# A change to a kernel

A Trainium2 kernel in raw Bass. Each change is traced through the code before it is run; then its result is given, and at the end why.

## The inputs

From the reference program:

~~~python
kernel_name = 'mk_recurrent_d2_jaxref_r8_946b6a'
~~~

The reference program's inputs, by name, type and shape:

~~~text
L0_attn_x: float32 [16, 256, 128]
L0_attn_Wq: float32 [128, 128]
L0_attn_Wk: float32 [128, 128]
L0_attn_Wv: float32 [128, 128]
L0_attn_Wu: float32 [128, 128]
L0_attn_bu: float32 [128]
L0_ffn_router_w: float32 [2, 8, 128]
L0_ffn_router_b: float32 [2, 8]
L0_ffn_expert_w: float32 [2, 8, 128, 128]
L0_ffn_expert_b: float32 [2, 8, 128]
L1_attn_W_K: float32 [128, 128]
L1_attn_W_V: float32 [128, 128]
L1_attn_W_Q: float32 [128, 128]
L1_attn_mem_W0: float32 [8, 32]
L1_attn_mem_W1: float32 [32, 8]
L1_attn_k_norm_w: float32 [8]
L1_attn_q_norm_w: float32 [8]
L1_attn_store_norm_w: float32 [128]
L1_attn_retrieve_norm_w: float32 [128]
L1_attn_alpha_w: float32 [128, 16]
L1_attn_alpha_b: float32 [16]
L1_attn_theta_w: float32 [128, 16]
L1_attn_theta_b: float32 [16]
L1_attn_eta_w: float32 [128, 16]
L1_attn_eta_b: float32 [16]
L1_ffn_shared_up: float32 [2, 64, 128]
L1_ffn_shared_down: float32 [2, 128, 64]
L1_ffn_routed_up: float32 [16, 64, 128]
L1_ffn_routed_down: float32 [16, 128, 64]
L1_ffn_router_w: float32 [16, 128]
~~~

## The kernel

This version passes the check below. Parts that the changes do not touch are left out, as marked.

~~~python
from contextlib import ExitStack
import concourse.bass as bass
from concourse import mybir
ALU = mybir.AluOpType
ACT = mybir.ActivationFunctionType
AX_X = mybir.AxisListType.X
F32 = mybir.dt.float32
F32R = mybir.dt.float32r
I32 = mybir.dt.int32
P = 128
B, S, D = 16, 256, 128
TT = S // P
NT = B * TT
# ... lines 14 to 20 left out
LN_EPS, RMS_EPS, PF_EPS = 1e-5, 1e-6, 1e-8
# ... lines 22 to 28 left out
T_Q, T_K, T_V, T_ROUTE, T_U, T_EXP, T_UP, T_DOWN, N_T = 0, 1, 2, 3, 4, 5, 21, 30, 39
# ... lines 30 to 32 left out
C_SELK = C_SELQ + 1
C_ONEK = C_SELK + 1
C_FILL0 = C_ONEK + 1
# ... lines 36 to 46 left out
N_C = C_HEAD + P
# ... lines 48 to 61 left out
        self.sem, self.per = sem, per
    def now(self, i, k=None):
        return max(1, i * self.per + self.per + (self.per if k is None else k))
    def before(self, i, k=None):
        return i * self.per + (self.per if k is None else k)
class Steps:
    def __init__(self, sem, per=0, turn=0):
        self.sem, self.per, self.turn, self.n = sem, per, turn, 0
    def one(self):
        self.n += 1
        return 1
    def value(self):
        return self.turn * self.per + self.n
    def end(self):
        assert self.n == self.per, (self.n, self.per)
def build(nc, consts, weights, vectors, L0_attn_x, out):
    ctx = ExitStack()
    with ctx:
        def sb(name, shape, dt=F32):
            return ctx.enter_context(nc.sbuf_tensor(name, shape, dt))
        def sem(name):
            return ctx.enter_context(nc.semaphore(name))
        cst = sb("cst", [P, N_C])
        ident = cst[:, C_ID:C_ID + P]
        ident_r = sb("ident_r", [P, P], F32R)
        wT = sb("wT", [P, N_T, P])
# ... lines 88 to 101 left out
        x_all = sb("x_all", [P, B, TT, D])
        stats = sb("stats", [P, NT, 6])
        mean = sb("mean", [P, NT])
        nrm = sb("nrm", [P, 2, NT])
        nrm_in = sb("nrm_in", [P, 2, NT])
        shift = sb("shift", [P, NT])
        nt0 = sb("nt0", [P, NT])
        nt1 = sb("nt1", [P, NT])
        newu = sb("newu", [P, 2 * NT])
        newt = sb("newt", [P, 2 * NT])
# ... lines 112 to 116 left out
        rest1 = sb("rest1", [P, TT, E1 + 8 - TOP1])
# ... lines 118 to 122 left out
        wk_rep = sb0("wk_rep", [P, NJ, P])
        wv_route = wT[:, T_V:T_ROUTE + 1, :].rearrange("p a n -> p (a n)")[:, 0:D + E0]
        exp_hi = sb0("exp_hi", [2 * E0, 2, D], F32R)
        exp_lo = sb0("exp_lo", [2 * E0, 2, D])
        exp_bs = sb0("exp_bs", [P, 2, D], F32R)
        maskT0 = sb0("maskT0", [P, 2, 2, S], F32R)
        xn = sb0("xn", [P, TT, D])
        xnT = sb0("xnT", [P, S])
        v1 = sb0("v1", [P, NV, TT * H, 32])
        work0 = sb0("work0", [P, TT, E0 + 8 - TOP0])
        find0 = sb0("find0", [P, TT, 8])
        rest0 = sb0("rest0", [P, TT, E0 + 8 - TOP0])
        psum = ctx.enter_context(nc.psum_tensor("psum", [P, 8, 512], F32))
        consts_in, weights_in, vec_in = sem("consts_in"), sem("weights_in"), sem("vec_in")
# ... lines 137 to 146 stand in the diff
                dve.wait_ge(chain.sem, done[k])
                dve.tensor_scalar(y.bitcast(I32), x.bitcast(I32), 1, None, ALU.logical_shift_right).then_inc(chain.sem, chain.one())
                done[k] = chain.value()
            for k, (y, x, t, u) in enumerate(roots):
                dve.wait_ge(chain.sem, done[k])
                dve.tensor_scalar(y.bitcast(I32), y.bitcast(I32), -1.0, RSQRT_MAGIC, ALU.mult, ALU.add).then_inc(chain.sem, chain.one())
                done[k] = chain.value()
            for cubic in (True, False):
                for k, (y, x, t, u) in enumerate(roots):
                    dve.wait_ge(chain.sem, done[k])
                    dve.tensor_tensor(t, y, y, ALU.mult).then_inc(chain.sem, chain.one())
                    done[k] = chain.value()
                for k, (y, x, t, u) in enumerate(roots):
                    dve.wait_ge(chain.sem, done[k])
                    if cubic:
                        dve.tensor_tensor(t, t, x, ALU.mult).then_inc(chain.sem, chain.one())
                    else:
                        dve.scalar_tensor_tensor(out=t, in0=t, scalar=-0.5, in1=x, op0=ALU.mult, op1=ALU.mult).then_inc(chain.sem, chain.one())
                    done[k] = chain.value()
                if cubic:
                    for k, (y, x, t, u) in enumerate(roots):
                        dve.wait_ge(chain.sem, done[k])
                        dve.tensor_scalar(u, t, 0.375, -1.25, ALU.mult, ALU.add).then_inc(chain.sem, chain.one())
                        done[k] = chain.value()
                    for k, (y, x, t, u) in enumerate(roots):
                        dve.wait_ge(chain.sem, done[k])
                        dve.tensor_tensor(t, t, u, ALU.mult).then_inc(chain.sem, chain.one())
                        done[k] = chain.value()
                for k, (y, x, t, u) in enumerate(roots):
                    dve.wait_ge(chain.sem, done[k])
                    dve.scalar_tensor_tensor(out=y, in0=t, scalar=1.875 if cubic else 1.5, in1=y, op0=ALU.add, op1=ALU.mult
# ... lines 178 to 217 stand in the diff
                xs = L0_attn_x.rearrange("b (t p) d -> p b t d", p=P)
                for q in range(XQ):
                    b0, b1 = q * (B // XQ), (q + 1) * (B // XQ)
                    sp.dma_start(x_all[:, b0:b1, :, :], xs[:, b0:b1, :, :]).then_inc(x_in[q], 16)
                    if q == 0:
                        sp.dma_start(wT[:, 0:T_U, :], weights[:, 0:T_U, :]).then_inc(weights_in, 16)
                sp.dma_start(wT[:, T_U:T_UP, :], weights[:, T_U:T_UP, :]).then_inc(weights_in, 16)
                sp.dma_start(wT[:, T_UP:N_T, :], weights[:, T_UP:N_T, :]).then_inc(late_in, 16)
            @block.gpsimd
            def _(pool):
                pool.memset(v1[:, :, :, :].rearrange("p b h c -> p (b h c)"), 0.0).then_inc(zeroed, 1)
                pool.memset(wq_rep[:, :, :], 0.0).then_inc(zeroed, 1)
                pool.memset(wk_rep[:, :, :], 0.0).then_inc(zeroed, 1)
                pool.wait_ge(zeroed, 3)
                pool.memset(v1[:, :, :, HD:HD + 1].rearrange("p b h c -> p (b h) c"), 1.0).then_inc(zeroed, 1)
            @block.scalar
            def _(act):
                act.dma_start(cst[:, 0:C_LATE], consts[:, 0:C_LATE]).then_inc(consts_in, 16)
# ... lines 236 to 241 stand in the diff
                pe.wait_ge(weights_in, 2 * 16)
# ... lines 243 to 252 stand in the diff
                    dve.tensor_copy(work[:, :, n:n + 8 - top_n], fillers).then_inc(ch.sem, ch.one())
                    dve.tensor_copy(find[:, :, top_n:8], fillers).then_inc(ch.sem, ch.one())
                dve.tensor_copy(ident_r[:, :], ident).then_inc(ch.sem, ch.one())
                for l in range(2):
                    dve.tensor_scalar(exp_bs[:, l, :], ident, 0.0, None, ALU.mult).then_inc(ch.sem, ch.one())
# ... lines 258 to 271 stand in the diff
                    for r, sign in enumerate(signs):
# ... lines 273 to 282 stand in the diff
            dve.tensor_scalar(maskT[:, :], cst[:, C_SEL1:C_SEL1 + S], 0.0, None, ALU.mult).then_inc(ch.sem, ch.one())
            for m, col in enumerate((0, 1, 0)):
                dve.tensor_scalar(w_pro[:, m * D:m * D + D], vec[:, V_PRO + m * D:V_PRO + m * D + D], norm_col[:, col:col + 1], None,
                                  ALU.mult).then_inc(ch.sem, ch.one())
            dve.tensor_scalar(w_pro[:, 3 * D:3 * D + 3 * H], vec[:, V_PRO + 3 * D:N_V], norm_col[:, 0:1], None, ALU.mult).then_inc(ch.sem, ch.one())
            dve.tensor_copy(w_pro[:, 3 * D + 3 * H:NPRO], wT[:, T_ROUTE, 2 * E0:2 * E0 + E1]).then_inc(ch.sem, ch.one())
        NMB = 2
        NQ = 3
        qhi, khi = sb0("qhi", [P, NJ, S], F32R), sb0("khi", [P, NJ, S], F32R)
# ... lines 292 to 345 left out
        rows_in = [[sem(f"rows_in{l}_{q}") for q in range(NMB)] for l in range(2)]
# ... lines 347 to 355 left out
        TURNS = range(-4, B + 3)
        def here(n):
            return 0 <= n < B
# ... lines 359 to 363 left out
        def choose(dve, chain, n, rounds, values, find, rest, taken):
            dve.wait_ge(chain.sem, chain.value())
            dve.sem_inc(choice_waits_met, 1)
# ... lines 367 to 371 left out
            dve.sem_inc(choice_waits_met, 1)
# ... lines 373 to 375 left out
        with nc.Block() as block:
            @block.tensor
            def _(pe):
                for sg in (xn_turned, v_made, qk_made, scores_made, max_turned, st_made, pv_made, o_turned, att_turned,
                           s_made, logits_made, *mask_turned, *chunk_used, *moe_made, g_turned):
                    pe.sem_inc(sg.sem, sg.per)
# ... lines 382 to 487 left out
                def experts(n, l, c):
# ... lines 489 to 501 left out
                    for e2 in range(2):
                        last = nc.tensor.matmul(pb[:, 0:S], wT[:, T_EXP + E0 * l + 2 * c + e2, :], xm[:, l, c % 2, e2, :],
                                                start=False, stop=(c == NCH - 1 and e2 == 1))
                    last.then_inc((chunk_used if c < NCH - 1 else moe_made)[l].sem, 1)
                def route_again(a):
# ... lines 507 to 509 left out
                    for t in range(TT):
                        last = nc.tensor.matmul(pb[:, t * E0:t * E0 + E0], yT[:, a % 2, t * P:t * P + P], wT[:, T_ROUTE, E0:2 * E0],
# ... lines 512 to 532 left out
                def unify(o):
# ... lines 534 to 536 left out
                    for t in range(TT):
                        last = nc.tensor.matmul(psum[:, 5, S + t * P:S + t * P + P], attT[:, t * P:t * P + P], wT[:, T_U, :],
# ... lines 539 to 571 left out
                    project_k(b, 6)
                    experts(e, 1, 3)
                    turn_maxima(a, 0)
                for i in TURNS:
                    turn(i)
            @block.scalar
            def _(act):
                for sg in (xn_ready, xnT_ready, v_ready, qk_high, probs_ready, o_copied, *maskT_ready, yT_ready, tanh_ready, attT_ready):
                    act.sem_inc(sg.sem, sg.per)
                act.wait_ge(dve_turn0, 1)
# ... lines 582 to 587 stand in the diff
                        ins = nc.scalar.activation(xn[:, t, :], x_all[:, b, t, :], ACT.Identity, bias=shift[:, k:k + 1],
                                                   scale=nrm[:, 0, k:k + 1])
                    ins.then_inc(xn_ready.sem, 1)
                def tokens_copy(b):
                    if not here(b):
                        return
                    act.wait_ge(xn_turned.sem, xn_turned.now(b))
                    act.wait_ge(chosen_x[0].sem, chosen_x[0].now(b - NXB))
                    act.wait_ge(v_made.sem, v_made.now(b - NXB))
                    act.wait_ge(qk_made.sem, qk_made.now(b - NXB))
# ... lines 598 to 606 left out
                def high_part(b, m):
# ... lines 608 to 614 left out
                    else:
                        nc.scalar.activation(khi[:, :, :], src, ACT.Identity, bias=cst[:, C_ONEK:C_ONEK + 1]
                                             ).then_inc(qk_high.sem, 1)
                def probs(e, u):
# ... lines 619 to 624 left out
                    nc.scalar.activation(pT[:, (NU * e + u) % NPT, :, :, :].rearrange("p g c n -> p g (c n)"), scr[:, 1, :, :],
                                         ACT.Exp).then_inc(probs_ready.sem, 1)
# ... lines 627 to 678 left out
                for i in TURNS:
                    turn(i)
            @block.sync
            def _(sp):
                written = Steps(rows_out)
                def spread(n, l):
                    if not here(n):
                        return
                    q = n % NMB
                    sp.wait_ge(maskT_ready[l].sem, maskT_ready[l].now(n))
                    sp.wait_ge(chosen_x[l].sem, chosen_x[l].now(n - NMB))
                    sp.dma_start(mask_rows[l, q], maskT0[0:E0, l, n % 2, :].bitcast(F32)).then_inc(rows_out, 16)
                    written.n += 16
                    sp.wait_ge(rows_out, written.value())
                    sp.dma_start(masks[:, l, q, :, :], mask_rows[l, q].partition_broadcast(P)).then_inc(rows_in[l][q], 16)
                def turn(i):
                    a, b = i + 1, i + 2
                    spread(b, 0)
                    spread(a, 1)
                for i in TURNS:
                    turn(i)
            @block.gpsimd
            def _(pool):
                for sg in (x_updated, *chosen_x):
                    pool.sem_inc(sg.sem, sg.per)
                def choose_tokens(n, l, c):
                    if not here(n):
                        return
                    q = n % NMB
                    src = yT[:, n % 2, :] if l else xnT2[:, n % NXB, :]
                    if c == 0:
                        pool.wait_ge(rows_in[l][q], 16 * (n // NMB + 1))
                        if l:
                            pool.wait_ge(yT_ready.sem, yT_ready.now(n))
                        else:
                            pool.wait_ge(xnT_ready.sem, xnT_ready.now(n))
                    if c >= 2:
                        pool.wait_ge(chunk_used[l].sem, chunk_used[l].now(n, c - 1))
                    else:
                        pool.wait_ge(moe_made[l].sem, moe_made[l].now(n - 1))
                    pool.tensor_tensor(xm[:, l, c % 2, :, :], masks[:, l, q, 2 * c:2 * c + 2, :],
                                       src.unsqueeze(1).to_broadcast([P, 2, S]), ALU.mult).then_inc(chosen_x[l].sem, 1)
                def update(o):
                    if not here(o):
                        return
                    pool.wait_ge(z_ready.sem, z_ready.now(o))
                    pool.tensor_tensor(x_all[:, o, :, :], x_all[:, o, :, :], zat[:, :, :], ALU.add).then_inc(x_updated.sem, 1)
                def turn(i):
                    n, e, a, b = i - 2, i, i + 1, i + 2
                    choose_tokens(a, 0, 1)
                    choose_tokens(a, 0, 2)
                    update(n)
                    choose_tokens(e, 1, 0)
                    choose_tokens(a, 0, 3)
                    choose_tokens(e, 1, 1)
                    choose_tokens(e, 1, 2)
                    choose_tokens(b, 0, 0)
                    choose_tokens(e, 1, 3)
                for i in TURNS:
                    turn(i)
            @block.vector
            def _(dve):
                for sg in (qk_ready, max_taken, max_placed, att_ready, router_read, logits_read, *mask_ready,
                           gT_ready, s_ready, z_ready):
                    dve.sem_inc(sg.sem, sg.per)
                ch, late, picks = Steps(dve_turn0), Steps(dve_late), [Steps(dve_route[l]) for l in range(2)]
                dve.tensor_scalar(mneg[:, :, :, :].rearrange("p t j c -> p (t j) c"), ident.unsqueeze(1).to_broadcast([P, TT * NJ, P]), 0.0, None, ALU.mult
                                  ).then_inc(ch.sem, ch.one())
                dve.wait_ge(ch.sem, ch.value())
                def pick(n, l, src, read):
                    dve.tensor_tensor(work0[:, :, 0:E0], src, rb_bc[:, l, :].unsqueeze(1).to_broadcast([P, TT, E0]),
                                      ALU.add).then_inc(read.sem, 1)
# ... lines 751 to 766 left out
                def strips(b, m):
# ... lines 768 to 773 left out
                    dve.scalar_tensor_tensor(out=st[:, b % NQ, :, :], in0=src, scalar=cst[:, sel:sel + 1], in1=hi[:, :, :].bitcast(F32),
                                             op0=ALU.mult, op1=ALU.add).then_inc(qk_ready.sem, 1)
# ... lines 776 to 784 left out
                def place_maxima(n, h):
# ... lines 786 to 790 left out
                    dve.tensor_tensor(q, pa.rearrange("p (j n) -> p j n", j=2), q.bitcast(F32), ALU.add).then_inc(max_placed.sem, 1)
                def attention(o):
# ... lines 793 to 796 left out
                    dve.reciprocal(rsum[:, :], oh[:, :, HD]).then_inc(ch.sem, ch.one())
                    dve.wait_ge(ch.sem, ch.value())
# ... lines 799 to 801 left out
                def gate(a):
# ... lines 803 to 806 left out
                    dve.scalar_tensor_tensor(out=gT0[:, a % 2, :], in0=th0[:, :], scalar=1.0, in1=pb[:, 0:S],
                                             op0=ALU.add, op1=ALU.mult).then_inc(gT_ready.sem, 1)
                def biased(o):
# ... lines 810 to 813 left out
                    dve.tensor_tensor(sat[:, :].rearrange("p (t d) -> p t d", t=TT), psum[:, 5, S:2 * S].rearrange("p (t d) -> p t d", t=TT),
                                      bu_bc[:, :].unsqueeze(1).to_broadcast([P, TT, D]), ALU.add).then_inc(s_ready.sem, 1)
# ... lines 816 to 823 left out
                def statistics(o):
# ... lines 825 to 827 left out
                    dve.sem_inc(choice_waits_met, 1)
                    for t in range(TT):
                        dve.bn_stats(stats[:, o * TT + t, :], x_all[:, o, t, :]).then_inc(stats_ready, 1)
                def turn(i):
# ... lines 832 to 840 left out
                    strips(b, 0)
                    statistics(m)
                    maximum(a, 5)
                    biased(o)
                    gated(o)
                    strips(b, 1)
                    maximum(a, 6)
                    gate(e)
                    place_maxima(a, 0)
# ... lines 850 to 865 stand in the diff
        R_KQ, R_Z, R_T, R_H = 0, 2 * TT * H, 3 * TT * H, 3 * TT * H + 1
        xn2 = sb("xn2", [P, 2, TT, D])
        xnTs = sb("xnTs", [P, NXT, S])
        pro = sb("pro", [P, 2, TT, 3 * D])
        sq = sb("sq", [P, TT, 2 * D])
        gl = sb("gl", [P, TT, 3 * H])
        th1 = sb("th1", [P, NTH, TT, 3 * H])
        thx = sb("thx", [P, TT, 2 * H, HD])
        ms = sb("ms", [P, NMS + TT * H])
# ... lines 875 to 957 left out
        TURNS1 = range(-7, B + 5)
# ... lines 959 to 963 left out
        with nc.Block() as block:
            @block.sync
            def _(sp):
                sp.wait_ge(zeros_set, 1)
                def set_weights(n):
                    if not here(n):
                        return
                    sp.wait_ge(qhid_made.sem, qhid_made.now(n - NWF))
                    sp.wait_ge(nw_turned.sem, nw_turned.now(n - NWF))
                    sp.dma_start(nwf[:, n % NWF, :], w_bd[:, :]).then_inc(defaults_set[n % NWF], 16)
                def set_output(n):
                    if not here(n):
                        return
                    sp.wait_ge(q_added.sem, q_added.now(n - NWF))
                    sp.wait_ge(zsq_ready.sem, zsq_ready.now(n - NWF))
                    sp.dma_start(hz[:, n % NWF, :, :], zeros[:, :, :]).then_inc(defaults_set[n % NWF], 16)
                def store(o):
                    if not here(o):
                        return
                    sp.wait_ge(y_ready.sem, y_ready.now(o))
                    sp.dma_start(out.rearrange("b (t p) d -> b p t d", p=P)[o], x_all[:, o, :, :]).then_inc(y_stored, 16)
                for i in TURNS1:
                    store(i - 2)
                    set_weights(i + 2)
                    set_output(i + 2)
                sp.wait_ge(y_stored, 16 * B)
            @block.gpsimd
            def _(pool):
                for sg in (weighted, thx_ready, kmv_ready, slope_ready, y_ready):
                    pool.sem_inc(sg.sem, sg.per)
                pool.memset(zeros[:, :, :], 0.0).then_inc(zeros_set, 1)
                def weigh_projections(f):
                    if not here(f):
                        return
                    pool.wait_ge(pro_ready.sem, pro_ready.now(f))
                    pool.wait_ge(kq_ready.sem, kq_ready.now(f - 2))
                    pool.tensor_tensor(prow[:, f % 2, :, :], pro[:, f % 2, :, 0:2 * D],
                                       knq_bc.unsqueeze(1).to_broadcast([P, TT, 2 * D]),
                                       ALU.mult).then_inc(weighted.sem, 1)
                def repeat_gates(g):
                    if not here(g):
                        return
                    pool.wait_ge(th1_ready.sem, th1_ready.now(g))
                    pool.wait_ge(gtotal_made.sem, gtotal_made.now(g - 1))
                    pool.tensor_copy(thx[:, :, :, :], th1[:, g % NTH, :, 0:2 * H].unsqueeze(3).to_broadcast([P, TT, 2 * H, HD])
                                     ).then_inc(thx_ready.sem, 1)
                def targets(k):
                    if not here(k):
                        return
                    pool.wait_ge(kq_ready.sem, kq_ready.now(k))
                    pool.wait_ge(dh_ready.sem, dh_ready.now(k - 2))
                    pool.tensor_tensor(kmv[:, k % 2, :, :], kq[:, k % NKQ, :, 0:D], pro[:, k % 2, :, 2 * D:3 * D], ALU.subtract
                                       ).then_inc(kmv_ready.sem, 1)
                def slopes(k, h):
                    if not here(k):
                        return
                    pool.wait_ge(bell_moved.sem, bell_moved.now(k))
                    pool.tensor_tensor(slope[:, k % 2, h, :, :], slope[:, k % 2, h, :, :], bell[:, h, :, :], ALU.add).then_inc(slope_ready.sem, 1)
                def update(o):
                    if not here(o):
                        return
                    pool.wait_ge(gate_read.sem, gate_read.now(o))
                    pool.tensor_tensor(x_all[:, o, :, :], x_all[:, o, :, :], y2[:, o % 2, :, :], ALU.add).then_inc(y_ready.sem, 1)
                def turn(i):
                    o, k, f = i - 1, i + 2, i + 3
                    weigh_projections(f)
                    update(o)
                    repeat_gates(k)
                    targets(f)
                    slopes(k, 1)
                    slopes(k, 0)
                for i in TURNS1:
                    turn(i)
            @block.tensor
            def _(pe):
                for sg in (xn1_turned, pro_made, up_made, kq_turned, khid_made, pre_made, h1T_made, h1_turned, gates_turned,
                           gates_spread, dh_turned, back_made, g1_made, g0_made, gtotal_made, nw_turned, qhid_made, h2T_made,
                           h2_turned, ffn_made, gf_turned):
                    pe.sem_inc(sg.sem, sg.per)
# ... lines 1043 to 1106 left out
                def up(k, m):
# ... lines 1108 to 1113 left out
                    for c in range(2 * m, min(2 * m + 2, NC1)):
                        last = nc.tensor.matmul(ph[:, m % 2, c % 2 * S:c % 2 * S + S], wT[:, T_UP + c, :], xnTs[:, k % NXT, :],
# ... lines 1116 to 1210 left out
                def total(g):
# ... lines 1212 to 1215 left out
                    for m, col in enumerate((C_MONE, C_ONE)):
                        for t in range(TT):
                            nc.tensor.matmul(pg[:, GS + m:GS + m + 1], thx[:, t, m * H:m * H + H, :].rearrange("p h d -> p (h d)"),
                                             cst[:, col:col + 1], start=(t == 0), stop=(t == TT - 1))
                    pe.wait_ge(gsum_ready.sem, gsum_ready.now(g))
                    nc.tensor.matmul(pg[:, GQ:GQ + 1], cst[:, C_HEAD:C_HEAD + P], gsum[:, :], start=True, stop=True
# ... lines 1222 to 1230 left out
                def down(g, c):
# ... lines 1232 to 1238 left out
                    last = nc.tensor.matmul(pf[:, 0:S], wT[:, T_DOWN + c, :], actT[:, g % 2, c, :], start=(c == 0), stop=(c == NC1 - 1))
# ... lines 1240 to 1278 left out
                    second_output(g)
                for i in TURNS1:
                    turn(i)
            @block.scalar
            def _(act):
                for sg in (xn1_ready, xn1T_ready, pro_ready, sq_ready, th1_ready, rex_ready, up_read, kqT_ready, khid_read, a1_ready,
                           h1T_copied, h1_ready, pre_squared, cdf_ready, bell_ready, gatesT_ready, dhT_ready, gsum_ready,
                           nwb_ready, nw1_ready, qhid_read, h2T_copied, h2_ready, zsq_ready, thf_ready):
                    act.sem_inc(sg.sem, sg.per)
# ... lines 1288 to 1293 stand in the diff
                        nc.scalar.activation(xn2[:, f % 2, t, :], x_all[:, f, t, :], ACT.Identity, scale=nrm[:, 0, m:m + 1],
                                             bias=shift[:, m:m + 1]).then_inc(xn1_ready.sem, 1)
                def tokens_copy(f):
                    if not here(f):
                        return
                    act.wait_ge(xn1_turned.sem, xn1_turned.now(f))
                    act.wait_ge(up_made.sem, up_made.now(f - NXT))
                    nc.scalar.activation(xnTs[:, f % NXT, :], pt[:, 0:S], ACT.Copy).then_inc(xn1T_ready.sem, 1)
                def scale_projections(f):
# ... lines 1303 to 1308 left out
                    for t in range(TT):
                        m = f * TT + t
                        nc.scalar.activation(pro[:, f % 2, t, :], ph[:, t, 0:3 * D], ACT.Copy, scale=nrm[:, 1, m:m + 1]
# ... lines 1312 to 1324 left out
                def router_exp(f):
# ... lines 1326 to 1329 left out
                    nc.scalar.activation(rex[:, :, :], rld[:, :, :], ACT.Exp).then_inc(rex_ready.sem, 1)
# ... lines 1331 to 1361 left out
                def bell_exp(k):
# ... lines 1363 to 1365 left out
                    nc.scalar.activation(bell[:, :, :, :], bell[:, :, :, :], ACT.Exp, scale=-0.5, bias=cst[:, C_LNPHI:C_LNPHI + 1]
# ... lines 1367 to 1483 left out
                    turn(i)
            @block.vector
            def _(dve):
                for sg in (pro_read, gl_ready, rld_ready, gates_ready, kq_squares, rooted, kq_ready, h_sums, bell_moved,
                           dh_ready, dh1_ready, gm_ready, sums_read, kp_ready, nw_ready, gated, hz_ready, z_squares, gT1_ready,
                           q_added, gate_read):
                    dve.sem_inc(sg.sem, sg.per)
                rt, pk = Steps(dve_root), Steps(dve_pick)
                def steps(sg, n):
# ... lines 1493 to 1498 stand in the diff
                    return ap.unsqueeze(2).to_broadcast([P, ap.shape[1], HD])
                def read_projections(f):
                    if not here(f):
                        return
                    dve.wait_ge(pro_made.sem, pro_made.now(f))
                    dve.wait_ge(pro_ready.sem, pro_ready.now(f))
                    dve.wait_ge(th1_ready.sem, th1_ready.now(f - 1))
                    for t in range(TT):
                        m = f * TT + t
                        dve.scalar_tensor_tensor(out=gl[:, t, :], in0=ph[:, t, 3 * D:3 * D + 3 * H], scalar=nrm[:, 1, m:m + 1],
                                                 in1=gate_b[:, :], op0=ALU.mult, op1=ALU.add).then_inc(gl_ready.sem, 1)
                    dve.tensor_copy(work1[:, :, 0:E1], ph[:, :, 3 * D + 3 * H:NPRO]).then_inc(pro_read.sem, 1)
                def pick(f):
# ... lines 1512 to 1515 left out
                    choose(dve, pk, E1, TOP1, work1, find1, rest1, TAKEN0)
                    dve.tensor_tensor(rld[:, :, :], work1[:, :, 0:E1], eight[:, :, 0:1].to_broadcast([P, TT, E1]), ALU.subtract
                                      ).then_inc(rld_ready.sem, 1)
                def gates(f):
# ... lines 1520 to 1523 left out
                    dve.tensor_reduce(rsm[:, :], rex[:, :, :], AX_X, ALU.add).then_inc(pk.sem, pk.one())
                    dve.scalar_tensor_tensor(out=prob[:, :, :], in0=rest1[:, :, 0:E1], scalar=TAKEN0, in1=rex[:, :, :],
                                             op0=ALU.is_equal, op1=ALU.mult).then_inc(pk.sem, pk.one())
                    dve.wait_ge(pk.sem, pk.value() - 1)
                    dve.reciprocal(rsm[:, :], rsm[:, :]).then_inc(pk.sem, pk.one())
# ... lines 1529 to 1534 left out
                    dve.tensor_tensor(mask1[:, f % 2, :, E1:2 * E1], prob[:, :, :], mask1[:, f % 2, :, 0:E1], ALU.subtract
                                      ).then_inc(gates_ready.sem, 1)
                def sum_squares(f):
# ... lines 1538 to 1541 left out
                    dve.tensor_reduce(ms[:, R_KQ:R_Z], sq[:, :, :].rearrange("p t (h d) -> p (t h) d", d=HD), AX_X, ALU.add
                                      ).then_inc(kq_squares.sem, 1)
                def roots(k):
                    if not 0 <= k < B + 3:
# ... lines 1546 to 1554 left out
                    dve.scalar_tensor_tensor(out=xr[:, :], in0=ms[:, 0:NMS], scalar=1.0 / HD, in1=cst[:, C_EPS:C_EPS + NMS],
                                             op0=ALU.mult, op1=ALU.add).then_inc(rt.sem, rt.one())
                    newton(dve, rt, (rinv[:, :], xr[:, :], scratch[:, :], scratch2[:, :]))
                    dve.sem_inc(rooted.sem, 1)
# ... lines 1559 to 1576 left out
                def first_sums(k):
# ... lines 1578 to 1584 left out
                    dve.tensor_reduce(ms[:, R_H:R_H + 2 * TT * H], hh[:, :, :, :].rearrange("p a t (h d) -> p (a t h) d", d=HD), AX_X, ALU.add
                                      ).then_inc(h_sums.sem, 1)
                def gradient(g):
# ... lines 1588 to 1594 left out
                    dve.scalar_tensor_tensor(out=cr[:, :, :], in0=th1[:, g % NTH, :, 2 * H:3 * H], scalar=1.0,
                                             in1=r.rearrange("p (t h) -> p t h", t=TT), op0=ALU.add, op1=ALU.mult).then_inc(gr.sem, gr.one())
                    dve.wait_ge(gr.sem, gr.value() - 1)
                    dve.tensor_tensor(wh[:, :], wh[:, :], ms[:, R_H + TT * H:R_H + 2 * TT * H], ALU.add).then_inc(gr.sem, gr.one())
# ... lines 1599 to 1602 left out
                    dve.scalar_tensor_tensor(out=wh[:, :], in0=wh[:, :], scalar=1.0, in1=r, op0=ALU.add, op1=ALU.mult
# ... lines 1604 to 1607 left out
                    dve.tensor_tensor(du[:, :, :], du[:, :, :], kmv[:, g % 2, :, :], ALU.add).then_inc(gr.sem, gr.one())
# ... lines 1609 to 1614 left out
                def hidden_gradient(g):
# ... lines 1616 to 1620 left out
                    dve.scalar_tensor_tensor(out=dh1[:, :, :, :], in0=slope[:, g % 2, :, :, :], scalar=1.0, in1=px,
                                             op0=ALU.add, op1=ALU.mult).then_inc(dh1_ready.sem, 1)
                def keep_blocks(g):
# ... lines 1624 to 1628 left out
                    dve.tensor_tensor(gm[:, g % 2, :], pg[:, 0:NW], cst[:, C_GM:C_GM + NW], ALU.mult).then_inc(gm_ready.sem, 1)
                def read_sums(g):
# ... lines 1631 to 1636 left out
                    dve.tensor_scalar(kp[:, g % 2, 0:2], pg[:, GS:GS + 2], 0.5 / S, 0.5, ALU.mult, ALU.add).then_inc(sums_read.sem, 1)
                    dve.wait_ge(sums_read.sem, sums_read.now(g))
                    dve.tensor_scalar(kp[:, g % 2, 2:3], kp[:, g % 2, 1:2], 0.0, None, ALU.mult).then_inc(kp_ready.sem, 1)
                def new_weights(n):
# ... lines 1641 to 1645 left out
                    dve.scalar_tensor_tensor(out=norm, in0=rinv[:, R_T:R_T + 1], scalar=xr[:, R_T:R_T + 1], in1=cst[:, C_TINY:C_TINY + 1],
                                             op0=ALU.mult, op1=ALU.add).then_inc(cl.sem, cl.one())
                    dve.wait_ge(cl.sem, cl.value())
                    dve.reciprocal(inv, norm).then_inc(cl.sem, cl.one())
# ... lines 1650 to 1653 left out
                    dve.scalar_tensor_tensor(out=nw[:, :], in0=gm[:, n % 2, :], scalar=factor, in1=nwb[:, :],
                                             op0=ALU.mult, op1=ALU.add).then_inc(cl.sem, cl.one())
# ... lines 1656 to 1659 left out
                    dve.sem_inc(choice_waits_met, 1)
# ... lines 1661 to 1667 left out
                def gate_output(g):
# ... lines 1669 to 1672 left out
                    dve.scalar_tensor_tensor(out=gT1[:, g % NGT, :], in0=thf[:, :], scalar=1.0, in1=pf[:, 0:S],
                                             op0=ALU.add, op1=ALU.mult).then_inc(gT1_ready.sem, 1)
                def finite(n):
# ... lines 1676 to 1682 left out
                    dve.sem_inc(choice_waits_met, 1)
                    dve.copy_predicated(hz[:, n % NWF, :, :], h2ok[:, :, :], h2[:, :, :]).then_inc(hz_ready.sem, 1)
                def second_sums(n):
# ... lines 1686 to 1689 left out
                    dve.tensor_reduce(ms[:, R_Z:R_T], heads(zsq[:, :, :]), AX_X, ALU.add).then_inc(z_squares.sem, 1)
                def add_queries(o):
# ... lines 1692 to 1699 left out
                    dve.tensor_tensor(y, y, kq[:, o % NKQ, :, D:2 * D], ALU.add).then_inc(q_added.sem, 1)
# ... lines 1701 to 1740 left out
def shape_constants():
# ... lines 1742 to 1747 left out
    c[:, C_ONEK] = p % 32 == 3 * HD
# ... lines 1749 to 1758 left out
    c[:, C_EPS:C_EPS + 2 * TT * H] = RMS_EPS
# ... lines 1760 to 1765 left out
def weight_tiles(a):
    import numpy as np
    w = np.zeros((P, N_T, P), np.float32)
    w[:, T_Q], w[:, T_K], w[:, T_V], w[:, T_U] = a["L0_attn_Wq"].T, a["L0_attn_Wk"].T, a["L0_attn_Wv"].T, a["L0_attn_Wu"].T
    w[:, T_ROUTE, 0:2 * E0] = a["L0_ffn_router_w"].reshape(2 * E0, D).T
    w[:, T_ROUTE, 2 * E0:2 * E0 + E1] = a["L1_ffn_router_w"].T
    w[:, T_EXP:T_UP] = a["L0_ffn_expert_w"].reshape(2 * E0, D, D).transpose(2, 0, 1)
    up = np.concatenate([a["L1_ffn_shared_up"], a["L1_ffn_routed_up"]])
    w[:, T_UP:T_DOWN] = up.reshape(NC1, 2 * FE, D).transpose(2, 0, 1)
# ... lines 1775 to 1798 left out
def kernel(**inputs):
# ... lines 1800 to 1805 left out
    arrays = {"consts": shape_constants(), "weights": weight_tiles(host), "vectors": vector_tiles(host),
              "in_L0_attn_x": host["L0_attn_x"]}
    args = [nc.dram_tensor(name, a.shape, _mybir.dt.from_np(a.dtype), kind="ExternalInput").ap() for name, a in arrays.items()]
    args.append(nc.dram_tensor("out", (B, S, D), F32, kind="ExternalOutput").ap())
# ... lines 1810 to 1812 left out
~~~

## The check

Each version is built for the chip and then run in the instruction-level simulator with its race detector on. The run must end, and the outputs must be finite and agree with the reference within bounds. A version can fail by a data race, a semaphore race, a deadlock, NaN or inf, wrong values, a read of memory that it has not written, or a refusal by the build. The simulator fills memory that was never written with NaN and refuses most reads of bytes that still belong to an earlier tile.

## Change 1, to the kernel above

~~~diff
--- before.py
+++ after.py
@@ -137,10 +137,11 @@
         late_in, x_in = sem("late_in"), [sem(f"x_in{q}") for q in range(4)]
         zeroed = sem("zeroed")
         dve_setup = sem("dve_setup")
-        stats_ready = sem("stats_ready")
+        stats_ready, rest_normed, late_normed = sem("stats_ready"), sem("rest_normed"), sem("late_normed")
         dve_mid = sem("dve_mid")
         layer0_done = sem("layer0_done")
         XQ = len(x_in)
+        BE = B - B // XQ
         def newton(dve, chain, *roots):
             done = [chain.value()] * len(roots)
             for k, (y, x, t, u) in enumerate(roots):
@@ -178,40 +179,41 @@
                                              ).then_inc(chain.sem, chain.one())
                     done[k] = chain.value()
             dve.wait_ge(chain.sem, chain.value())
-        def layer_stats(dve, chain, second):
-            me, mo = stats[:, :, 1], stats[:, :, 4]
-            dve.tensor_tensor(nt0[:, :], me, mo, ALU.add).then_inc(chain.sem, chain.one())
+        def layer_stats(dve, chain, second, b0, b1):
+            m = slice(b0 * TT, b1 * TT)
+            two_t, two_u = newt[:, :].rearrange("p (a n) -> p a n", a=2), newu[:, :].rearrange("p (a n) -> p a n", a=2)
+            me, mo = stats[:, m, 1], stats[:, m, 4]
+            dve.tensor_tensor(nt0[:, m], me, mo, ALU.add).then_inc(chain.sem, chain.one())
+            dve.tensor_tensor(nt1[:, m], me, mo, ALU.subtract).then_inc(chain.sem, chain.one())
             dve.wait_ge(chain.sem, chain.value())
-            dve.tensor_scalar(mean[:, :], nt0[:, :], 0.5, None, ALU.mult).then_inc(chain.sem, chain.one())
-            dve.tensor_tensor(nt1[:, :], me, mo, ALU.subtract).then_inc(chain.sem, chain.one())
-            dve.wait_ge(chain.sem, chain.value())
-            dve.scalar_tensor_tensor(out=nt1[:, :], in0=nt1[:, :], scalar=0.25, in1=nt1[:, :],
+            dve.tensor_scalar(mean[:, m], nt0[:, m], 0.5, None, ALU.mult).then_inc(chain.sem, chain.one())
+            dve.scalar_tensor_tensor(out=nt1[:, m], in0=nt1[:, m], scalar=0.25, in1=nt1[:, m],
                                      op0=ALU.mult, op1=ALU.mult).then_inc(chain.sem, chain.one())
             dve.wait_ge(chain.sem, chain.value())
-            dve.tensor_tensor(nt0[:, :], stats[:, :, 2], stats[:, :, 5], ALU.add).then_inc(chain.sem, chain.one())
+            dve.tensor_tensor(nt0[:, m], stats[:, m, 2], stats[:, m, 5], ALU.add).then_inc(chain.sem, chain.one())
             dve.wait_ge(chain.sem, chain.value())
-            dve.scalar_tensor_tensor(out=nt0[:, :], in0=nt0[:, :], scalar=1.0 / D, in1=nt1[:, :],
+            dve.scalar_tensor_tensor(out=nt0[:, m], in0=nt0[:, m], scalar=1.0 / D, in1=nt1[:, m],
                                      op0=ALU.mult, op1=ALU.add).then_inc(chain.sem, chain.one())
             dve.wait_ge(chain.sem, chain.value())
-            dve.tensor_scalar(nrm_in[:, 0, :], nt0[:, :], LN_EPS, None, ALU.add).then_inc(chain.sem, chain.one())
+            dve.tensor_scalar(nrm_in[:, 0, m], nt0[:, m], LN_EPS, None, ALU.add).then_inc(chain.sem, chain.one())
             dve.wait_ge(chain.sem, chain.value())
-            def shifts():
-                dve.scalar_tensor_tensor(out=shift[:, :], in0=mean[:, :], scalar=-1.0, in1=nrm[:, 0, :],
-                                         op0=ALU.mult, op1=ALU.mult).then_inc(chain.sem, chain.one())
+            if second:
+                dve.reciprocal(nt1[:, m], nrm_in[:, 0, m]).then_inc(chain.sem, chain.one())
                 dve.wait_ge(chain.sem, chain.value())
-            if not second:
-                newton(dve, chain, (nrm[:, 0, :], nrm_in[:, 0, :], newt[:, 0:NT], newu[:, 0:NT]))
-                shifts()
-                return
-            dve.reciprocal(nt1[:, :], nrm_in[:, 0, :]).then_inc(chain.sem, chain.one())
+                dve.tensor_tensor(nt1[:, m], nt0[:, m], nt1[:, m], ALU.mult).then_inc(chain.sem, chain.one())
+                dve.wait_ge(chain.sem, chain.value())
+                dve.tensor_scalar(nrm_in[:, 1, m], nt1[:, m], RMS_EPS, None, ALU.add).then_inc(chain.sem, chain.one())
+                dve.wait_ge(chain.sem, chain.value())
+                newton(dve, chain, (nrm[:, :, m], nrm_in[:, :, m], two_t[:, :, m], two_u[:, :, m]))
+            else:
+                newton(dve, chain, (nrm[:, 0, m], nrm_in[:, 0, m], newt[:, m], newu[:, m]))
+            dve.scalar_tensor_tensor(out=shift[:, m], in0=mean[:, m], scalar=-1.0, in1=nrm[:, 0, m],
+                                     op0=ALU.mult, op1=ALU.mult).then_inc(chain.sem, chain.one())
             dve.wait_ge(chain.sem, chain.value())
-            dve.tensor_tensor(nt1[:, :], nt0[:, :], nt1[:, :], ALU.mult).then_inc(chain.sem, chain.one())
-            dve.wait_ge(chain.sem, chain.value())
-            dve.tensor_scalar(nrm_in[:, 1, :], nt1[:, :], RMS_EPS, None, ALU.add).then_inc(chain.sem, chain.one())
-            dve.wait_ge(chain.sem, chain.value())
-            newton(dve, chain, (nrm[:, :, :].rearrange("p a n -> p (a n)"), nrm_in[:, :, :].rearrange("p a n -> p (a n)"),
-                                newt[:, :], newu[:, :]))
-            shifts()
+        def rows(dve, q):
+            dve.wait_ge(x_in[q], 16)
+            for g in range(q * NT // XQ, (q + 1) * NT // XQ):
+                dve.bn_stats(stats[:, g, :], x_all[:, g // TT, g % TT, :]).then_inc(stats_ready, 1)
         with nc.Block() as block:
             @block.sync
             def _(sp):
@@ -236,6 +238,8 @@
                 act.dma_start(vec[:, 0:V_LATE], vectors[:, 0:V_LATE]).then_inc(vec_in, 16)
                 act.dma_start(vec[:, V_LATE:N_V], vectors[:, V_LATE:N_V]).then_inc(late_in, 16)
                 act.dma_start(cst[:, C_LATE:N_C], consts[:, C_LATE:N_C]).then_inc(late_in, 16)
+                act.wait_ge(consts_in, 16)
+                nc.scalar.activation(rest1[:, 0, 0:1], cst[:, C_ONEK:C_ONEK + 1], ACT.Exp)
             @block.tensor
             def _(pe):
                 pe.wait_ge(consts_in, 16)
@@ -243,10 +247,6 @@
             @block.vector
             def _(dve):
                 ch = Steps(dve_setup)
-                def rows(q):
-                    dve.wait_ge(x_in[q], 16)
-                    for g in range(q * NT // XQ, (q + 1) * NT // XQ):
-                        dve.bn_stats(stats[:, g, :], x_all[:, g // TT, g % TT, :]).then_inc(stats_ready, 1)
                 dve.wait_ge(consts_in, 16)
                 for work, find, n, top_n, fill in ((work0, find0, E0, TOP0, C_FILL0), (work1, find1, E1, TOP1, C_FILL1)):
                     fillers = cst[:, fill:fill + 8 - top_n].unsqueeze(1).to_broadcast([P, TT, 8 - top_n])
@@ -258,14 +258,13 @@
                     for a in range(2):
                         dve.tensor_scalar(maskT0[:, l, a, :].rearrange("p (t n) -> p t n", t=TT), ident.unsqueeze(1).to_broadcast([P, TT, P]),
                                           0.0, None, ALU.mult).then_inc(ch.sem, ch.one())
-                rows(0)
+                rows(dve, 0)
                 dve.wait_ge(vec_in, 16)
                 dve.tensor_copy(exp_hi[:, :, :], exp_b).then_inc(ch.sem, ch.one())
                 dve.tensor_scalar(exp_lo[:, :, :], exp_b, cst[0:2 * E0, C_LOW:C_LOW + 1], None, ALU.mult).then_inc(ch.sem, ch.one())
                 dve.wait_ge(ch.sem, ch.value())
                 dve.scalar_tensor_tensor(out=exp_bs[0:2 * E0, :, :], in0=exp_hi[:, :, :].bitcast(F32), scalar=cst[0:2 * E0, C_LOW + 1:C_LOW + 2],
                                          in1=exp_lo[:, :, :], op0=ALU.mult, op1=ALU.add).then_inc(ch.sem, ch.one())
-                rows(1)
                 dve.wait_ge(weights_in, 16)
                 dve.wait_ge(zeroed, 4)
                 for rep_w, t, signs in ((wq_rep, T_Q, (1, -1, 1)), (wk_rep, T_K, (1, 1, -1))):
@@ -273,10 +272,8 @@
                         dve.tensor_scalar(
                      rep_w[:, :, :].rearrange("p j (g c) -> p (j g) c", g=NG)[:, :, HD * r:HD * r + HD],
                      wT[:, t, :].rearrange("p (h d) -> p h d", h=H), sign / ATT_SCALE, None, ALU.mult).then_inc(ch.sem, ch.one())
-                rows(2)
-                rows(3)
-                dve.wait_ge(stats_ready, NT)
-                layer_stats(dve, ch, False)
+                dve.wait_ge(stats_ready, NT // XQ)
+                layer_stats(dve, ch, False, 0, B // XQ)
         def second_weights(dve, ch):
             dve.wait_ge(late_in, 3 * 16)
             dve.tensor_copy(sel1[:, :, :], cst[:, C_SEL1:C_SEL1 + 8 * P].rearrange("e (a p) -> e a p", p=P)).then_inc(ch.sem, ch.one())
@@ -582,6 +579,8 @@
                 def normalise(b):
                     if not here(b):
                         return
+                    if b >= B // XQ:
+                        act.wait_ge(rest_normed, 1)
                     act.wait_ge(xn_turned.sem, xn_turned.now(b - 1))
                     for t in range(TT):
                         k = b * TT + t
@@ -850,16 +849,21 @@
                     maximum(a, 7)
                     route(f)
                 for i in TURNS:
-                    if i == TURNS[-1]:
+                    if i == TURNS[-2]:
+                        dve.wait_ge(stats_ready, NT + BE * TT)
+                        layer_stats(dve, late, True, 0, BE)
                         second_weights(dve, late)
                     turn(i)
+                    if i == TURNS[0]:
+                        rows(dve, 1)
+                    if i == TURNS[1]:
+                        rows(dve, 2)
+                        rows(dve, 3)
+                    if i == TURNS[2]:
+                        dve.wait_ge(stats_ready, NT)
+                        layer_stats(dve, late, False, B // XQ, B)
+                        dve.sem_inc(rest_normed, 1)
         big.close()
-        with nc.Block() as block:
-            @block.vector
-            def _(dve):
-                ch = Steps(dve_mid)
-                dve.wait_ge(stats_ready, 2 * NT)
-                layer_stats(dve, ch, True)
         HW = H * HID // 2
         NXT, NTH, NKQ, NQT, NGT, NWF = 4, 4, 5, 3, 4, 3
         NMS = 2 * TT * H + TT * H + 1 + TT * H
@@ -1288,6 +1292,8 @@
                 def normalise(f):
                     if not here(f):
                         return
+                    if f >= BE:
+                        act.wait_ge(late_normed, 1)
                     act.wait_ge(xn1_turned.sem, xn1_turned.now(f - 2))
                     for t in range(TT):
                         m = f * TT + t
@@ -1493,6 +1499,10 @@
                     return Steps(sg.sem, sg.per, n + 1)
                 dve.tensor_scalar(ms[:, :], cst[:, 0:NMS + TT * H], 0.0, 1.0, ALU.mult, ALU.add).then_inc(rt.sem, rt.one())
                 dve.wait_ge(rt.sem, rt.value())
+                fin = Steps(dve_mid)
+                dve.wait_ge(stats_ready, 2 * NT)
+                layer_stats(dve, fin, True, BE, B)
+                dve.sem_inc(late_normed, 1)
                 def heads(ap):
                     return ap.rearrange("p t (h d) -> p (t h) d", d=HD)
                 def per_head(ap):
~~~

### Trace

1. The hunks in order.
 - Semaphores: `rest_normed` and `late_normed` are added. `BE = B - B // XQ` is 16 - 4 = 12.
 - `layer_stats` takes `b0, b1` and works on columns `m = slice(b0*TT, b1*TT)` of `nt0, nt1, mean, nrm, nrm_in, newt, newu, shift`. `rows` moves out of the setup block and takes `dve`.
 - Setup scalar queue: a wait on `consts_in`, then an Exp activation into `rest1[:, 0, 0:1]`.
 - Setup vector queue: only `rows(dve, 0)` and `layer_stats(dve, ch, False, 0, 4)` stay, with the wait lowered to `NT // XQ`.
 - Layer 0 scalar `normalise`: waits on `rest_normed` for b >= 4.
 - Layer 0 vector loop: `rows` 1 to 3 and the rest of the statistics go into the first three turns. `layer_stats(..., True, 0, 12)` and `second_weights` go before `TURNS[-2]`. The middle block is removed.
 - Layer 1 scalar `normalise`: waits on `late_normed` for f >= 12.
 - Layer 1 vector: `fin` on `dve_mid` handles batches 12 to 15, then `late_normed`.

2. Is the arithmetic of `layer_stats` unchanged? The sum goes to `nt0` and the difference to `nt1`, followed by a wait. `mean = 0.5*nt0` and `nt1 = 0.25*nt1*nt1` follow, then a wait. Only then is `nt0` rewritten with `stats[:, m, 2] + stats[:, m, 5]`, so `mean` has already read it. The rest is the old sequence on a slice. Before the shift, `newton` ends with `dve.wait_ge(chain.sem, chain.value())`, and the shift has its own wait after it. The Trainium skill warns that the Vector engine needs a semaphore for a same-engine read after write. Each dependent pair here has one.

3. Are the operands legal? For `True, 0, 12`, `m` is 0:24, `nrm[:, :, m]` is [128, 2, 24], and `nrm_in[:, :, m]` has the same shape. `newt` is [128, 64]; it is rearranged to [128, 2, 32] and sliced to [128, 2, 24]. The bitcast F32 to I32 keeps the element size, so a strided 3-D view is sound. `stats[:, m, 1]` is [128, 24]. All operands are in SBUF and start at partition 0. This closes.

4. Setup counts: NT = 32 and XQ = 4. `rows(dve, 0)` covers g = 0..7, which is batches 0..3, the extent of `x_in[0]`. The wait `stats_ready >= 8` is met by those eight increments. Columns 0:8 of `nrm` and `shift` are then final and their chain has been waited for.

5. The added Exp. Its source `cst[:, C_ONEK]` belongs to the early constants. It must be under `C_LATE`, whose value is on a left-out line, and `C_ONEK` stands third in the chain after `C_SELQ`, far from the late `C_SEL1` and `C_HEAD`. Only the DMA of `cst[:, 0:C_LATE]` feeds `consts_in`, so 16 means it has landed. Does the write to `rest1` race? The setup vector code writes `work` and `find`, not `rest`. The next printed use is `choose(dve, pk, E1, TOP1, work1, find1, rest1, TAKEN0)` in layer 1. The Trainium skill gives the scalar queue as strict FIFO. Many later activations raise semaphores that the vector engine waits for before that use, besides two block ends. The result is not read. This closes.

6. Layer 0 first turns, TURNS = -4..18. After turn -4: `rows(1)`, g = 8..15, `stats_ready` 16. After turn -3: `rows(2)` and `rows(3)`, reaching 32. After turn -2: `wait_ge(stats_ready, 32)`, statistics for columns 8:32, `rest_normed` +1. Could `statistics(m)` have added to the count by then? Its range needs m = 15 by i = 18, and pool's `update(n)` has n = i - 2, so the index for statistics is about i - 3 and negative through turn -2. The increments all come from one in-order engine, so 32 means exactly the row statistics.

7. Can this deadlock? The scalar engine blocks at `normalise(4)` until vector finishes turn -2. Batch 0 is normalised no earlier than turn -4, so batch 4 comes no earlier than turn 0. Vector in turn -2 handles `strips(b, 0)` with b = 0 and other low-index work. Would that need scalar work behind `normalise(4)`? It needs batches 0 to 2 or so, which lie in front of it on the scalar queue. `x_in` DMAs were all queued in setup and depend on nothing. No cycle appears.

8. Does every reader of `x_all` for b >= 4 still see landed data, now that setup no longer waits for `x_in[1..3]`? Scalar reads after `rest_normed`, which follows vector's waits on all three. Pool's `update(o)` waits for `z_ready`, raised by vector after those waits. The layer 1 readers come later. Ordered. The `sem_inc` is preceded by the full chain wait in `layer_stats`, so it cannot run ahead of the data.

9. Middle and end of layer 0. Before turn 17 the wait is `NT + BE*TT` = 32 + 24 = 56. With m = i - 3, turns up to 16 have run statistics for 0..13, giving 32 + 28 = 60. The wait is on the engine's own earlier instructions and is met. Even the first 56 increments cover batches 0..11.

10. Does overwriting `nrm`, `shift` columns 0:24 there race with scalar's `normalise`? Vector has waited for `x_updated` of batch 13, which follows the entire pipeline of that batch, including `normalise(13)`. Reads for batches 0..11 precede it on the scalar FIFO. Batches 14 and 15 use columns 28:32, untouched. Old `stats` of batches 0..11 have already been replaced by the layer 1 inputs.

11. `second_weights` one turn earlier: it writes `sel1`, `maskT` and `w_pro`, and reads `cst`, `vec` and `wT`. Does layer 0 use any of these destinations? Layer 0's own mask is `maskT0`, and its weights are `wT`, which is only read, and `wq_rep`, `wk_rep` and `exp_bs`. The allocations of `sel1` and `w_pro` are on left-out lines, but layer 1 needs them after `big.close()`, so they outlive layer 0. The wait on `late_in` for 48 is met by three DMAs issued in setup.

12. `late` chain: both `layer_stats` calls and `second_weights` count on the same `Steps(dve_late)` with per = 0, so values only grow. The setup `ch` and `fin` use separate semaphores. `dve_mid` had only the removed block as its user.

13. What went with the middle block? Its wait `stats_ready >= 64` reappears at the start of the layer 1 vector block. Were the `second_weights` writes relying on it? After them comes vector's `statistics(15)`, which waits for pool's update of batch 15. The Vector queue is strict FIFO by the Trainium skill, so `w_pro` is complete before the block ends. `nrm` and `shift` 0:24 were chain-waited earlier.

14. Layer 1: `fin` writes columns 24:32 after 64. Scalar's `normalise(f)` for f >= 12 waits `late_normed`. `scale_projections(f)` reads `nrm[:, 1, m]` later on the same queue, and needs the projection of those tokens anyway. Vector's own `gl` read follows the waited chain. Batches 0..11 read columns finished in the former block. `fin` waits on nothing from other engines in this block, so no cycle arises.

15. Two more semaphores are taken; the Trainium skill gives 256 per core. The total cannot be formed from the printed lines. No large buffer is added.

16. Weighing: no fault is found in counts, slices or orders. The riskiest new access is the rewrite of `nrm`/`shift` 0:24 while layer 0 is still running; the statistics of batch 13 and the column split close it. The forecast is a pass, with residual doubt on the left-out index lines and the semaphore total.

Verdict before the run: it passes the check (chance of passing: 87 in 100).

### Result

The version failed with a semaphore race.

~~~text
SemaphoreRace: DVE (I-107) waits for semaphore $101 weights_in >= 16, which can be met by SP (I-53) (incremented it to 16) and also by SP (I-57) (incremented it to 32): on hardware the wait may pass after either.
~~~

## Trying a fix

The message names the setup line `dve.wait_ge(weights_in, 16)`. SP raises `weights_in` twice: the DMA of `wT[:, 0:T_U, :]` (I-53, to 16) and, three `x_in` DMAs later, that of `wT[:, T_U:T_UP, :]` (I-57, to 32). Each adds 16 in per-engine parts, so parts of the second can fill a count of 16 while the first still lacks some. Removing `rows(1)` set this off: its wait on `x_in[1]`, whose DMA follows I-53 on SP, stood before this wait and likely ordered I-53's increments before it. A repair must count both increments, or order the second. The tensor queue already waits for `2 * 16` in the same block, so counting both fits here and takes no further semaphore. `late_in` is already awaited in full.

~~~diff
--- before.py
+++ after.py
@@ -266,5 +266,5 @@
                 dve.scalar_tensor_tensor(out=exp_bs[0:2 * E0, :, :], in0=exp_hi[:, :, :].bitcast(F32), scalar=cst[0:2 * E0, C_LOW + 1:C_LOW + 2],
                                          in1=exp_lo[:, :, :], op0=ALU.mult, op1=ALU.add).then_inc(ch.sem, ch.one())
-                dve.wait_ge(weights_in, 16)
+                dve.wait_ge(weights_in, 2 * 16)
                 dve.wait_ge(zeroed, 4)
                 for rep_w, t, signs in ((wq_rep, T_Q, (1, -1, 1)), (wk_rep, T_K, (1, 1, -1))):
~~~

A count of 32 needs every increment of both DMAs, so no uncounted increment can stand in for one of I-53. Both DMAs are issued without a wait, hence no deadlock follows. The remaining risk lies in later parts that the first failure hid: `stats_ready` waited at 56 after some 60 increments, the moved statistics in layer 0, the Exp into `rest1`, and the semaphore total. These look ordered, though left-out lines bear on them. Chance of passing: 82 in 100.

The patched version passed the check.

The run confirms that a wait for 32 removes the reported race and uncovers no other; the patched version was not run on a chip. It cures the fault but adds more order than needed: the `wq_rep` and `wk_rep` writes now also await `wT[:, T_U:T_UP, :]`, which they do not read. "A repair must count both increments, or order the second" is too narrow: a semaphore per load, or finishing the first load before the wait, also serves.

## Why change 1 failed

An increment that a `>=` wait did not count is safe when ordered after the wait or after the increments it counted, or when the waiter already knew that the counted ones had landed. By the Trainium skill's DMA page, a semaphore write lands after that engine's earlier writes. Both loads span 128 partitions and so all 16 engines, so the old `x_in[1]` wait covered the first `wT` load, whichever increment then met the wait for 16. A chip could be harmed, though no chip run shows it: the count can fill early, and `wT[:, t, :]` could be read stale.

The trace in hindsight. No step visited `dve.wait_ge(weights_in, 16)`. Step 1 lists the removal of rows 1 to 3 from setup. Step 8 asks only whether "every reader of `x_all`" is still covered, and step 13 traces only the waits of the removed middle block. The removed `x_in[1]` wait was assumed to guard `x_all` alone. With that wait gone, two printed lines with `.then_inc(weights_in, 16)` face a wait for 16, which showed the fault before the run. Step 16's "no fault is found in counts, slices or orders" and the forecast of a pass are therefore the false conclusions.

Other weak closures did not decide the result. Steps 6 and 9 use "i - 3" for `statistics(m)`, and step 10's batch 13 rests on it; that index is not printed, only pool's `n = i - 2` is. Step 7's "batches 0 to 2 or so" is an estimate. Step 13 infers that `w_pro` is complete from a FIFO queue, although issue on the queue does not by itself show completion. The patched version keeps all these places and passes.

To carry over. When a wait on a DMA semaphore is removed or moved, list the earlier DMAs on that queue which it also covered. Then check each later wait for less than the total on a semaphore that several DMAs increment.
